# A change to a kernel

A Trainium2 kernel in raw Bass. Each change is traced through the code before it is run; then its result is given, and at the end why.

## The inputs

The reference program's inputs, by name, type and shape:

~~~text
L0_attn_x: float32 [2, 1024, 128]
L0_attn_w_down_q: float32 [64, 128]
L0_attn_w_down_kv: float32 [64, 128]
L0_attn_w_up_q: float32 [1024, 64]
L0_attn_w_up_k: float32 [1024, 64]
L0_attn_w_up_v: float32 [1024, 64]
L0_attn_w_out: float32 [128, 1024]
L0_attn_ln_scale: float32 [128]
L0_attn_ln_bias: float32 [128]
L0_ffn_gate_w: float32 [128, 8]
L0_ffn_gate_b: float32 [8]
L0_ffn_w1: float32 [8, 128, 512]
L0_ffn_b1: float32 [8, 512]
L0_ffn_w2: float32 [8, 512, 128]
L0_ffn_b2: float32 [8, 128]
L0_c: float32 [2, 128]
L0_wmod: float32 [128, 768]
~~~

## The kernel

This version passes the check below. Parts that the changes do not touch are left out, as marked.

~~~python
from contextlib import ExitStack
import numpy as np
import concourse.bass as bass
from concourse import mybir
ALU = mybir.AluOpType
ACT = mybir.ActivationFunctionType
AX = mybir.AxisListType
F32 = mybir.dt.float32
F32R = mybir.dt.float32r
I32 = mybir.dt.int32
P = 128
B, S, D = 2, 1024, 128
H, DH, LAT = 16, 64, 64
NT = B * S // P
TB = S // P
HP = H // 2
NPAIR = B * HP
HALF = 512
QUART = 256
NSTEP = 2 * TB
NGRP = NSTEP // 2
NMAX = 2 * TB
E, F = 8, 512
NSL = TB + E - 1
GS = 3
NG = B * NSL // GS
NA = NG // B
WROW = 2 * F + F // P + D
PARTS = [(0, 4), (4, 8), (8, 12), (12, 15), (15, 16)]
EPS = 1e-5
SCALE = 0.125
UNITS = [(1, 0), (1, 1), (0, 0), (1, 2), (1, 3), (0, 1), (0, 2), (0, 3)]
WIDE_UNITS = [(1, 0), (0, 0), (1, 1), (0, 1)]
def ge(eng, sem, value):
    if value > 0:
        eng.wait_ge(sem, value)
def build(nc, t, out):
    ctx = ExitStack()
    with ctx:
        def sb(name, shape, dt=F32):
            return ctx.enter_context(nc.sbuf_tensor(name, shape, dt))
        def pb(name, shape=(P, HALF), dt=F32):
            return ctx.enter_context(nc.psum_tensor(name, list(shape), dt))
        def sem(name):
            return ctx.enter_context(nc.semaphore(name))
        x_sb = sb("x_sb", [P, NT, D])
        h0 = sb("h0", [P, NT, D])
        hn = sb("hn", [P, NT, D])
        hT = sb("hT", [P, B * S])
# ... lines 50 to 52 left out
        ident = sb("ident", [P, P])
        ones = sb("ones", [P, 64])
# ... lines 55 to 59 left out
        mod = sb("mod", [P, B, 6, D])
        lns = sb("lns", [P, 2])
        bst = sb("bst", [P, NT, 6])
        mv = sb("mv", [P, NT, 2])
        sd = sb("sd", [P, 2, NT])
        shift = sb("shift", [P, TB])
        rot = sb("rot", [P, 2, S])
# ... lines 67 to 78 left out
        probs = sb("probs", [P, 4, 2, HALF])
        acc = sb("acc", [P, 3, 2, HALF])
        mx = sb("mx", [P, 2, 2, TB])
        nm = sb("nm", [P, 2, 2, 4], F32R)
# ... lines 83 to 88 stand in the diff
        w_first = sb("w_first", [P, WROW])
        moe = sb("moe", [P, 4 * GS + 2, D])
# ... lines 91 to 95 left out
        flat = lambda a: a.rearrange("p a n -> p (a n)")
        p_flat = probs[:].rearrange("p s h n -> p (s h n)")
# ... lines 98 to 102 left out
        turn_b = [h2T[:, n * HALF:(n + 1) * HALF] for n in range(2)] + [rr[:, 1, :], acc[:, 2, 1, :]]
        latent_raw = [moe[:].rearrange("p a d -> p (a d)")[64:128, n * HALF:(n + 1) * HALF] for n in range(3)]
# ... lines 105 to 112 stand in the diff
        b2_sb = [x[:, WROW - D:WROW] for x in wb]
        xs = moe[:, 0:2 * GS, :].rearrange("p (g t) d -> p g t d", g=2)
        ys = moe[:, 2 * GS:4 * GS, :].rearrange("p (g t) d -> p g t d", g=2)
# ... lines 116 to 118 left out
        gw_sb = sb("gw_sb", [P, E])
        gb_sb = sb("gb_sb", [P, E])
        zero = sb("zero", [P, D])
        tri = sb("tri", [P, P])
        ones_sq = sb("ones_sq", [P, P])
        half_neg = sb("half_neg", [P, TB])
# ... lines 125 to 129 left out
        cn = sb("cn", [P, 6, E])
# ... lines 131 to 134 left out
        ps_s = pb("ps_s", (P, 4, HALF))
        ps_m = pb("ps_m", (P, 2, HALF))
        ps_o = pb("ps_o")
        ps_x = pb("ps_x")
        signals = {
# ... lines 140 to 182 left out
            "max_row": "both heads' maxima of half the queries, negated (vector)",
            "scores": "both heads' scores of a step, less the maximum (tensor)",
# ... lines 185 to 201 stand in the diff
            "logits": "biased, less their maximum (vector)",
            "logit_exp": "their exponentials (scalar)",
            "counts": "running counts of the experts' tokens (vector)",
            "counts_before": "summed over partitions (tensor)",
            "weighted": "a batch's tokens times their score (vector)",
            "slots": "first a batch's slots, then its tiles' experts (vector)",
            "slots_T": "a tile of slots transposed (tensor)",
            "slots_in": "and in SBUF (scalar, then vector)",
            "hidden_product": "a tile's hidden layer (tensor)",
# ... lines 211 to 217 stand in the diff
        c_in, wmod_in, lns_in, down_in, rot_in, vo_in, gatew_in = [
# ... lines 219 to 222 left out
        den_cols_in, inv_out, inv_in = sem("den_cols_in"), sem("inv_out"), sem("inv_in")
# ... lines 224 to 229 left out
        block = ctx.enter_context(nc.Block())
        LAST = NPAIR - 1
        def n_step(p, st):
            return NSTEP * p + st + 1
# ... lines 234 to 245 stand in the diff
            return p + 1 + (half if p == LAST else 0)
        def buf(p, half):
            return 2 if half else p % 2
        def quarter(j):
            return slice(32 * j, 32 * j + 32)
# ... lines 251 to 256 left out
        def lowers(q):
            return (s["pool_lower"], 4) if q == 1 else (s["lower"], all_units(q))
        def all_units(q):
            return n_unit(q, 3 if q < 2 else 7)
# ... lines 261 to 273 left out
        def max_tile(n):
# ... lines 275 to 281 stand in the diff
        V_BANK = [ps_m[:, 0, :], ps_m[:, 0, :]]
# ... lines 283 to 288 stand in the diff
        def _(pe):
# ... lines 290 to 354 left out
            def score(p, st):
                half, kt = divmod(st, TB)
                if st == 0:
                    pe.wait_ge(*lowers(p))
# ... lines 359 to 368 stand in the diff
                    nc.tensor.matmul(bank[h], k_hi[rows(h), p % 3, kc], q_hi[rows(h), p % 3, qc], start=True, stop=False)
# ... lines 370 to 376 left out
            def pv(p, st):
# ... lines 378 to 384 left out
                ins.then_inc(s["sums"], 1)
            def denominators(p, bank):
                for half in range(2):
                    wait_adds(pe, p, TB * half + TB - 1)
                    for h in range(2):
# ... lines 390 to 401 stand in the diff
                    pe.wait_ge(s["g_gated"], p // HP + 1)
                for n in range(4):
                    ins = nc.tensor.matmul(bank[:, n * P:(n + 1) * P], ou[:, buf(p, half), n * P:(n + 1) * P],
                                           g_all[:, p // HP, p % HP, :], start=True, stop=True)
                ins.then_inc(s["out_product"], 1)
# ... lines 407 to 422 left out
            for n in range(NMAX):
# ... lines 424 to 434 left out
                if n == 14:
# ... lines 436 to 458 stand in the diff
                        maxima(p + 1, 2 * g)
                    score(p, 2 * g)
# ... lines 461 to 474 stand in the diff
                        if n >= 0:
# ... lines 476 to 495 stand in the diff
                    pe.wait_ge(group_in[g % 2], 16 * (k // (2 * GS) + 1))
                ge(pe, s["slots_in"], k)
                nc.tensor.transpose(ps_s[:, 2, 0:P], xs[:, g % 2, i % GS, :], ident[:]).then_inc(s["slots_T"], 1)
# ... lines 499 to 506 left out
            def down_e(i, k):
                pe.wait_ge(s["hidden"], k + 1)
# ... lines 509 to 515 stand in the diff
                    slots_T(0, k0)
                for i in range(2 * GS):
                    up_e(i, k0 + i)
                    if i < 2 * GS - 1 or follow:
                        slots_T((i + 1) % (2 * GS), k0 + i + 1)
                    if i or k0:
# ... lines 522 to 537 stand in the diff
        @block.scalar
        def _(act):
            act.wait_ge(c_in, 16)
            nc.scalar.activation(c_e[:, 0, :], c_col[:], ACT.Exp, scale=-1.0).then_inc(s["cond_exp"], 1)
            def root(n):
                act.wait_ge(s["var_ready"], n)
                ts = slice(0, TB) if n <= 2 else slice(TB, NT)
# ... lines 545 to 579 left out
            def upper(q, u):
                w, c = unit_columns(q, u)
                act.wait_ge(s["rotated"], n_unit(q, u))
                if q >= 3:
                    act.wait_ge(s["scores"], n_step(q - 3, NSTEP - 1))
                nc.scalar.copy(hi_of[w][:, q % 3, c], unit_banks(q, u)[0]).then_inc(s["upper"], 1)
            def expo(p, st):
                act.wait_ge(s["scores"], n_step(p, st))
# ... lines 588 to 603 stand in the diff
            for n in range(4):
# ... lines 605 to 633 left out
            for n in range(4, 8):
# ... lines 635 to 653 stand in the diff
                        upper(p + 2, g - 1)
                    expo(p, 2 * g)
                    expo(p, 2 * g + 1)
                    if g == 0 and p > 0:
# ... lines 658 to 668 stand in the diff
                for c in range(4):
                    ins = nc.scalar.activation(hid[i % 2][:, c * P:(c + 1) * P], ps_s[:, i % 2, c * P:(c + 1) * P], ACT.Relu,
                                               bias=b1_sb[i][:, c:c + 1])
# ... lines 672 to 676 left out
            def y_out(i, k):
                act.wait_ge(s["y_product"], k + 1)
                ge(act, group_out[i // GS], 16 * (k // (2 * GS)))
                nc.scalar.copy(ys[:, i // GS, i % GS, :], ps_s[:, 3, 0:D]).then_inc(s["y_copied"], 1)
            slots_out(0, 0)
            for k in range(NA * GS):
                if k + 1 < NA * GS:
                    slots_out((k + 1) % (2 * GS), k + 1)
# ... lines 685 to 692 stand in the diff
                if k == NA * GS:
                    y_out((k - 1) % (2 * GS), k - 1)
        @block.gpsimd
        def _(pool):
# ... lines 697 to 725 left out
            def wide(b, m):
                return mod[:, b, m:m + 1, :].to_broadcast([P, TB, D])
# ... lines 728 to 780 left out
            gated(0)
# ... lines 782 to 799 stand in the diff
                pool.wait_ge(s["weighted"], b + 1)
# ... lines 801 to 812 stand in the diff
                        pool.wait_ge(s["added"], n_add(p - 1, NSTEP - 1))
                        latent_lower(p + 3)
                        pool.wait_ge(s["latent_lo"], p + 4)
                    if st == 0 and p < 4:
# ... lines 817 to 834 stand in the diff
                    pool.wait_ge(group_out[n], 16 * ((groups + 1 - n) // 2))
                for k in range(b * TB, (b + 1) * TB):
                    nc.gpsimd.indirect_dma_start(out=yg[:, k, :], out_offset=None, in_=ys_dram[b],
                                                 in_offset=bass.IndirectOffsetOnAxis(ap=slot[:, k:k + 1], axis=0)
                                                 ).then_inc(gathered[[k < n1 for _, n1 in PARTS].index(True)], 16)
        @block.vector
        def _(dve):
            seq = [0]
            V = nc.vector
            def then(ins):
                seq[0] += 1
                ins.then_inc(s["vector_step"], 1)
                dve.wait_ge(s["vector_step"], seq[0])
            V.memset(ones[:], 1.0)
            V.memset(one_row[:].bitcast(F32), 0.0)
# ... lines 850 to 855 stand in the diff
# ... lines 856 to 859 left out
                ts = slice(tiles[0], tiles[-1] + 1)
                V.tensor_scalar_add(sd[:, 0, ts], mv[:, ts, 1], EPS).then_inc(s["var_ready"], 1)
            def inverse(tiles, n):
# ... lines 863 to 915 left out
                V.tensor_tensor(straight, straight, part, ALU.add).then_inc(s["rotated"], 1)
# ... lines 917 to 956 left out
            for n in range(8, NMAX):
# ... lines 958 to 968 stand in the diff
            def out_add(p, half, bank):
                dve.wait_ge(s["out_product"], n_part(p, half))
                if p % HP == 0 and half == 0:
                    dve.wait_ge(s["residual"], 2 * (p // HP) + 2)
# ... lines 973 to 1009 stand in the diff
            by_exp = lambda a: a.rearrange("p (e t) -> p e t", e=E)
            def judge(b):
                r = [by_tok(rt[b][:, n, :]) for n in range(8)]
                dve.wait_ge(s["logit_product"], b + 1)
# ... lines 1014 to 1020 stand in the diff
                r = [by_tok(rt[b][:, n, :]) for n in range(8)]
# ... lines 1022 to 1050 left out
            def scaled(b):
                for k in range(b * TB, (b + 1) * TB):
                    ins = V.tensor_scalar(xw[:, k, :], h2[:, k, :], rs[:, 10, k - b * TB:k - b * TB + 1], None, ALU.mult)
                ins.then_inc(s["weighted"], 1)
# ... lines 1055 to 1061 stand in the diff
                then(V.tensor_tensor_scan(cn[:, 3, :], ones_sq[:, 0:E], cn[:, 2, :], 0.0, ALU.mult, ALU.add))
                then(V.tensor_tensor(cn[:, 4, :], cn[:, 3, :], cn[:, 2, :], ALU.subtract))
                then(V.scalar_tensor_tensor(out=cn[:, 5, :], in0=cn[:, 4, :], scalar=float(P), in1=cn[:, 0, :],
                                            op0=ALU.mult, op1=ALU.add))
                then(V.tensor_tensor(by_exp(at), by_exp(count), cn[:, 5, :].unsqueeze(2).to_broadcast([P, E, TB]), ALU.add))
                then(V.tensor_tensor(at, at, one_hot, ALU.mult))
                then(V.reduce_sum(rs[:, 0, :], at.rearrange("p (e t) -> p t e", e=E), AX.X))
                V.tensor_scalar_add(slot[:, b * TB:(b + 1) * TB], rs[:, 0, :], -1.0).then_inc(s["slots"], 1)
                then(V.tensor_tensor(cmp3[:], cn[:, 3, :].unsqueeze(2).to_broadcast([P, E, NSL]),
                                     tix[:].unsqueeze(1).to_broadcast([P, E, NSL]), ALU.is_le))
                then(V.reduce_sum(tcount[:], cmp3[:].rearrange("p e t -> p t e"), AX.X))
                V.tensor_scalar(eid[:, b * NSL:(b + 1) * NSL], tcount[:], float(E - 1), None, ALU.min).then_inc(s["slots"], 1)
# ... lines 1074 to 1082 stand in the diff
                    q, u = (p + 2, g - 1) if g else (p + 1, NGRP - 1)
                    if 2 <= q <= LAST:
                        lower(q, u)
                    if p < LAST:
                        reduce_max(p + 1, 2 * g + 1)
                        if g % 4 == 3:
# ... lines 1089 to 1135 stand in the diff
            find_slots(1)
            def slots_out(i, k):
                dve.wait_ge(s["slots_T"], k + 1)
# ... lines 1139 to 1143 left out
                V.tensor_tensor(ys[:, i // GS, i % GS, :], ps_s[:, 3, 0:D], b2_sb[i], ALU.add).then_inc(s["y_copied"], 1)
            def tiles(k0, first, i0=0):
                slots_out(i0, k0 + i0)
                for i in range(i0, 2 * GS):
                    if i < 2 * GS - 1:
                        slots_out(i + 1, k0 + i + 1)
                    if i > i0 or not first:
                        y_out((i - 1) % (2 * GS), k0 + i - 1)
# ... lines 1152 to 1162 left out
        def _(sp):
# ... lines 1164 to 1166 left out
            def max_rows(q, half):
# ... lines 1168 to 1170 left out
                for h in range(2):
                    for n in range(4):
                        row = neg_row[64 * h:64 * h + 1, q % 2, half * HALF + n * P:half * HALF + (n + 1) * P]
                        sp.dma_start(row.bitcast(F32), nm[:, half, h, n:n + 1].bitcast(F32)).then_inc(row_placed[half], 16)
            def den_cols(p, halves):
                sp.wait_ge(s["den_read"], n_den(p))
# ... lines 1177 to 1183 stand in the diff
                some = slice(halves[0], halves[-1] + 1)
                sp.dma_start(rd_dram[some].rearrange("a h (p f) -> p (a h) f", f=4),
                             rc[:, some, :, :].rearrange("p a h f -> p (a h) f")).then_inc(inv_out, 16)
            def inv_spread(p, halves):
                sp.wait_ge(inv_out, 16 * (p + 1))
                for half in halves:
                    for h in range(2):
                        sp.dma_start(rr[64 * h:64 * h + 64, half, :],
                                     rd_dram[half, h:h + 1, :].to_broadcast([64, HALF])).then_inc(inv_in, 16)
# ... lines 1193 to 1220 left out
            for p in range(NPAIR):
# ... lines 1222 to 1226 left out
                if p < LAST:
# ... lines 1228 to 1245 stand in the diff
                b = g // NA
                return dram[b][(g - b * NA) * (GS * P):(g - b * NA + 1) * (GS * P), :].rearrange("(t p) d -> p t d", p=P)
            def slots_in(g, par):
                ge(sp, s["slots_T"], GS * (g - 1))
# ... lines 1250 to 1256 stand in the diff
                slots_in(g, par)
# ... lines 1258 to 1315 left out
~~~

## The check

Each version is built for the chip and then run in the instruction-level simulator with its race detector on. The run must end, and the outputs must be finite and agree with the reference within bounds. A version can fail by a data race, a semaphore race, a deadlock, NaN or inf, wrong values, a read of memory that it has not written, or a refusal by the build. The simulator fills memory that was never written with NaN and refuses most reads of bytes that still belong to an earlier tile.

## Change 1, to the kernel above

~~~diff
--- before.py
+++ after.py
@@ -83,6 +83,8 @@
         den = sb("den", [P, HALF])
         denc = sb("denc", [P, 2, 2, 4])
         rc = sb("rc", [P, 2, 2, 4])
+        rc_col = sb("rc_col", [P, 2, 8])
+        head_row = sb("head_row", [P, 2])
         rr = sb("rr", [P, 2, HALF])
         ou = sb("ou", [P, 3, HALF])
         h2T = sb("h2T", [P, S])
@@ -105,8 +107,9 @@
         latent_raw.append(rt_sb[:].rearrange("p a d -> p (a d)")[64:128, 0:HALF])
         g_all = hT[:].rearrange("p (b j d) -> p b j d", b=B, d=D)
         h2, xw, yg = hn, h0, hn
-        wb = ([w_first[:], flat(rot[:])[:, 0:WROW]] + [p_flat[:, n * WROW:(n + 1) * WROW] for n in range(3)]
-              + [hT[:, 0:WROW]])
+        wb = ([w_first[:], flat(rot[:])[:, 0:WROW]]
+              + [acc[:].rearrange("p b h n -> p (b h n)")[:, n * WROW:(n + 1) * WROW] for n in range(2)]
+              + [p_flat[:, n * WROW:(n + 1) * WROW] for n in range(2)])
         w1_sb = [x[:, 0:F] for x in wb]
         w2_sb = [x[:, F:2 * F] for x in wb]
         b1_sb = [x[:, 2 * F:2 * F + F // P] for x in wb]
@@ -185,17 +188,20 @@
             "probs": "their probabilities (scalar)",
             "sums": "values times a step's probabilities, both heads (tensor)",
             "added": "a step is in the sums of probabilities (gpsimd)",
-            "added_last": "the same for head 1 of the last pair's second half (vector)",
             "den_product": "a pair's denominators; half of the last pair's (tensor)",
-            "den_read": "and read (scalar, the last half vector)",
+            "den_read": "and read (scalar)",
+            "den_columns": "half of the last pair's, queries on partitions (tensor)",
             "inverses": "denominators inverted (vector)",
             "sums_copied": "latent sums of half a pair are in SBUF (scalar)",
             "divided": "and divided (vector)",
             "out_product": "half a pair's share of the output (tensor)",
             "out_added": "and added to x (vector)",
-            "var2_ready": "variances after the attention (vector)",
-            "inv2_ready": "their inverse roots (gpsimd)",
-            "norm2": "a batch's second block input (vector)",
+            "var2_ready": "variances of batch 0's sums, then of batch 1's by halves (vector)",
+            "inv2_step": "a step of batch 0's inverse roots (gpsimd)",
+            "inv2_ready": "the inverse roots, batch 0's with their shifts (gpsimd)",
+            "norm2_rows": "batch 0's sums normalised (scalar)",
+            "norm2_scaled": "and scaled (gpsimd)",
+            "norm2": "second block input: batch 0's (gpsimd), then batch 1's by halves (vector)",
             "norm2_T": "half of it transposed (tensor)",
             "norm2_features": "and in SBUF (scalar)",
             "logit_product": "a batch's logits (tensor)",
@@ -211,7 +217,6 @@
             "hidden": "with bias and relu (scalar)",
             "y_product": "a tile's outputs (tensor)",
             "y_copied": "and in SBUF (scalar, then vector with b2)",
-            "y_biased": "b2 added to them (gpsimd)",
             "done": "a part of the result (vector)",
         }
         s = {n: sem("s_" + n) for n in signals}
@@ -234,12 +239,8 @@
         def n_add(p, st):
             half, kt = divmod(st, TB)
             return 2 * (TB - 1) * p + (TB - 1) * half + max(kt, 1)
-        def n_add_last(st):
-            return max(st - TB, 1)
         def wait_adds(eng, p, st):
             eng.wait_ge(s["added"], n_add(p, st))
-            if p == LAST and st >= TB:
-                eng.wait_ge(s["added_last"], n_add_last(st))
         def n_part(p, half):
             return 2 * p + half + 1
         def n_den(p, half=0):
@@ -275,7 +276,7 @@
             return 4 * (n // TB) + n % TB // 2, n % 2
         def rows(h):
             return slice(64 * h, 64 * h + 64)
-        T_H2, T_CN = 6, 9
+        T_FEAT, T_LOG, T_CN = (0, 2), 3, 7
         T_BANK = [ps_s[:, 0, :], ps_s[:, 1, :], ps_m[:, 0, :], ps_m[:, 1, :]]
         C_BANK = [ps_s[:, 2, :], ps_s[:, 3, :], ps_s[:, 0, :], ps_s[:, 1, :],
                   ps_m[:, 0, :], ps_m[:, 1, :], ps_o[:], ps_x[:]]
@@ -283,6 +284,9 @@
         U_BANKS = [(ps_s[:, 0, :], ps_s[:, 1, :]), (ps_s[:, 2, :], ps_s[:, 3, :]), (ps_m[:, 0, :], ps_m[:, 1, :]), (ps_o[:], ps_x[:])]
         def unit_banks(q, u):
             return U_BANKS[u] if q < 2 else (ps_x[:, 0:QUART], ps_x[:, QUART:HALF])
+        last_banks = [(ps_m[:, 0, :], ps_x[:]), (ps_x[:], ps_m[:, 1, :])]
+        logit_bank = [ps_x[:], ps_m[:, 0, :]]
+        count_bank = [ps_x[:], ps_m[:, 1, :]]
         def max_banks(q, n):
             return ps_s[:, 2 * (n % 2):2 * (n % 2) + 2, :] if q == 0 else ps_m[:]
         @block.tensor
@@ -359,10 +363,12 @@
                 ge(pe, s["probs"], n_step(p, st) - 2)
                 if kt == 0:
                     pe.wait_ge(row_placed[half], 128 * (p + 1))
-                if p > 0 and st == 3:
+                if p > 0 and st == (5 if p == LAST else 3):
                     pe.wait_ge(s["den_read"], n_den(p - 1))
-                if p > 0 and st in (11, 15):
+                if 0 < p < LAST and st in (11, 15):
                     pe.wait_ge(s["out_added"], n_part(p - 1, st == 15))
+                if p == LAST and st == 13:
+                    pe.wait_ge(s["out_added"], n_part(p - 1, 0))
                 kc, qc = slice(kt * P, (kt + 1) * P), slice(half * HALF, (half + 1) * HALF)
                 bank = [ps_s[:, 2 * (st % 2) + h, :] for h in range(2)]
                 for h in range(2):
@@ -390,12 +396,32 @@
                         ins = nc.tensor.matmul(bank[quarter(2 * half + h), :], ones[:, 0:32], acc[:, buf(p, half), h, :],
                                                start=True, stop=True)
                 ins.then_inc(s["den_product"], 1)
-            def last_denominators(half, bank):
-                wait_adds(pe, LAST, TB * half + TB - 1)
-                for h in range(2):
-                    ins = nc.tensor.matmul(bank[64 * h:64 * h + 64, :], ones[:], acc[:, buf(LAST, half), h, :],
+            def den_steps(st):
+                half, kt = divmod(st, TB)
+                for n in range(2):
+                    for h in range(2):
+                        ins = nc.tensor.matmul(ps_m[quarter(2 * h + n), half, :], ones[:, 0:32], probs[:, (st + n) % 4, h, :],
+                                               start=(kt == 0), stop=(kt == TB - 2))
+                if kt == TB - 2:
+                    ins.then_inc(s["den_product"], 1)
+            def den_columns(half):
+                pe.wait_ge(s["den_read"], n_den(LAST, half))
+                ge(pe, s["out_added"], n_part(LAST, 0) if half else 0)
+                for n in range(4):
+                    ins = nc.tensor.matmul(ps_m[:, 0, 2 * n:2 * n + 2], den[:, n * P:(n + 1) * P], head_row[:],
                                            start=True, stop=True)
-                ins.then_inc(s["den_product"], 1)
+                ins.then_inc(s["den_columns"], 1)
+            def last_outputs(half):
+                pe.wait_ge(s["sums_copied"], n_part(LAST, half))
+                if half == 0:
+                    pe.wait_ge(s["inverses"], n_den(LAST, 0))
+                pe.wait_ge(s["out_added"], n_part(LAST, half) - 1)
+                for n in range(4):
+                    for h in range(2):
+                        ins = nc.tensor.matmul(last_banks[half][h][:, n * P:(n + 1) * P],
+                                               ou[rows(h), buf(LAST, half), n * P:(n + 1) * P],
+                                               g_all[rows(h), LAST // HP, LAST % HP, :], start=True, stop=True)
+                ins.then_inc(s["out_product"], 1)
             def outputs(p, half, bank):
                 pe.wait_ge(s["divided"], n_part(p, half))
                 if p % HP == 0 and half == 0:
@@ -436,23 +462,26 @@
                     pe.wait_ge(s["latent_copied"], 2)
                     values(1)
             pe.wait_ge(s["values"], 2)
-            def h2_features(b):
-                pe.wait_ge(s["norm2"], b + 1)
-                for g in range(2):
-                    for n in range(4):
-                        ins = nc.tensor.transpose(ps_m[:, g, n * P:(n + 1) * P], h2[:, TB * b + 4 * g + n, :], ident[:])
-                    ins.then_inc(s["norm2_T"], 1)
+            def h2_features(b, g):
+                pe.wait_ge(s["norm2"], g + 2 if b else 1)
+                bank = ps_m[:, g, :] if b else ps_x[:]
+                if b == 0:
+                    pe.wait_ge(*lowers(LAST))
+                    ge(pe, s["norm2_features"], g)
+                for n in range(4):
+                    ins = nc.tensor.transpose(bank[:, n * P:(n + 1) * P], h2[:, TB * b + 4 * g + n, :], ident[:])
+                ins.then_inc(s["norm2_T"], 1)
             def logits(b):
                 pe.wait_ge(s["norm2_features"], 2 * b + 2)
                 for n in range(TB):
-                    ins = nc.tensor.matmul(ps_m[:, 0, n * E:(n + 1) * E], h2T[:, n * P:(n + 1) * P], gw_sb[:],
+                    ins = nc.tensor.matmul(logit_bank[b][:, n * E:(n + 1) * E], h2T[:, n * P:(n + 1) * P], gw_sb[:],
                                            start=True, stop=True)
                 ins.then_inc(s["logit_product"], 1)
             def counts_before(b):
                 pe.wait_ge(s["counts"], b + 1)
                 last_tile = rt[b][:, 9, :].rearrange("p (e t) -> p e t", e=E)[:, :, TB - 1]
-                nc.tensor.matmul(ps_m[:, 1, 0:E], tri[:], last_tile, start=True, stop=True)
-                nc.tensor.matmul(ps_m[:, 1, E:2 * E], ones_sq[:], last_tile, start=True, stop=True).then_inc(s["counts_before"], 1)
+                nc.tensor.matmul(count_bank[b][:, 0:E], tri[:], last_tile, start=True, stop=True)
+                nc.tensor.matmul(count_bank[b][:, E:2 * E], ones_sq[:], last_tile, start=True, stop=True).then_inc(s["counts_before"], 1)
             for p in range(NPAIR):
                 for g in range(NGRP):
                     if p < LAST:
@@ -461,14 +490,16 @@
                     score(p, 2 * g + 1)
                     if p < LAST:
                         maxima(p + 1, 2 * g + 1)
-                    if p == LAST:
-                        if g == 0:
-                            pe.wait_ge(s["max_reduced"], NMAX * NPAIR)
-                            h2_features(0)
-                        if g == 1:
+                    if p == LAST - 1:
+                        if g in (1, 2):
+                            h2_features(0, g - 1)
+                        if g == 3:
                             logits(0)
-                        if g == 4:
-                            counts_before(0)
+                    if p == LAST and g == 1:
+                        pe.wait_ge(s["max_reduced"], NMAX * NPAIR)
+                    if p == LAST and g > 0:
+                        pe.wait_ge(s["probs"], n_step(p, 2 * g - 1))
+                        den_steps(2 * g - 2)
                     if p + 2 <= LAST:
                         up(p + 2, g)
                     for n in (2 * g - 2, 2 * g - 1):
@@ -476,20 +507,33 @@
                             pv(p, n)
                         elif p > 0:
                             pv(p - 1, NSTEP + n)
-                    if p > 0 and g in (0, 4, 6):
-                        pe.wait_ge(s["probs"], n_step(p, 2 * g + 1))
-                    if p > 0 and g == 0:
-                        denominators(p - 1, ps_s[:, 2, :])
-                    if p > 0 and g == 4:
-                        outputs(p - 1, 0, ps_s[:, 3, :])
-                    if p > 0 and g == 6:
-                        outputs(p - 1, 1, ps_s[:, 3, :])
-                    if g == 5 and p == LAST:
-                        last_denominators(0, ps_x[:])
+                    if p == LAST:
+                        if g == 3:
+                            counts_before(0)
+                        if g in (1, 5):
+                            pe.wait_ge(s["probs"], n_step(p, 2 * g + 1))
+                        if g == 1:
+                            denominators(p - 1, ps_s[:, 2, :])
+                        if g == 5:
+                            outputs(p - 1, 0, ps_s[:, 3, :])
+                            outputs(p - 1, 1, ps_x[:])
+                            den_columns(0)
+                        if g == 6:
+                            last_outputs(0)
+                    elif p > 0:
+                        if g in (0, 4, 6):
+                            pe.wait_ge(s["probs"], n_step(p, 2 * g + 1))
+                        if g == 0:
+                            denominators(p - 1, ps_s[:, 2, :])
+                        if g == 4:
+                            outputs(p - 1, 0, ps_s[:, 3, :])
+                        if g == 6:
+                            outputs(p - 1, 1, ps_s[:, 3, :])
+            pe.wait_ge(s["probs"], NSTEP * NPAIR)
+            den_steps(NSTEP - 2)
             pv(LAST, NSTEP - 2)
             pv(LAST, NSTEP - 1)
-            pe.wait_ge(s["den_read"], n_den(LAST))
-            last_denominators(1, ps_x[:])
+            den_columns(1)
             def slots_T(i, k):
                 g = i // GS
                 if i % GS == 0:
@@ -509,7 +553,9 @@
                 ge(pe, s["y_copied"], k)
                 for c in range(4):
                     ins = nc.tensor.matmul(ps_s[:, 3, 0:D], hid[i % 2][:, c * P:(c + 1) * P],
-                                           w2_sb[i][:, c * P:(c + 1) * P], start=(c == 0), stop=(c == 3))
+                                           w2_sb[i][:, c * P:(c + 1) * P], start=(c == 0), stop=(c == 3 and k >= NA * GS))
+                if k < NA * GS:
+                    ins = nc.tensor.matmul(ps_s[:, 3, 0:D], ones_sq[0:1, :], b2_sb[i][0:1, :], start=False, stop=True)
                 ins.then_inc(s["y_product"], 1)
             def tiles(k0, lead=True, follow=True, between={}):
                 if lead:
@@ -522,16 +568,11 @@
                         down_e((i - 1) % (2 * GS), k0 + i - 1)
                     if i in between:
                         between[i]()
-            pe.wait_ge(s["probs"], NSTEP * NPAIR)
-            pe.wait_ge(s["out_added"], n_part(LAST, 0) - 1)
-            pe.wait_ge(s["den_read"], n_den(LAST, 1))
-            outputs(LAST, 0, ps_x[:])
-            def last_outputs():
-                pe.wait_ge(s["out_added"], n_part(LAST, 0))
-                outputs(LAST, 1, ps_x[:])
-            tiles(0, between={0: last_outputs})
-            tiles(2 * GS, lead=False, between={T_H2 - 2 * GS: lambda: (h2_features(1), logits(1)),
-                                               T_CN - 2 * GS: lambda: counts_before(1)})
+            slots_T(0, 0)
+            last_outputs(1)
+            tiles(0, lead=False, between={T_FEAT[0]: lambda: h2_features(1, 0), T_FEAT[1]: lambda: h2_features(1, 1),
+                                          T_LOG: lambda: logits(1)})
+            tiles(2 * GS, lead=False, between={T_CN - 2 * GS: lambda: counts_before(1)})
             for g2 in range(2, NG // 2):
                 tiles(g2 * (2 * GS), lead=g2 > 2, follow=False)
             down_e(2 * GS - 1, NG * GS - 1)
@@ -588,16 +629,18 @@
                 n = n_step(p, st) - 4
                 if n > 0:
                     act.wait_ge(s["sums"], n)
-                    wait_adds(act, *divmod(n - 1, NSTEP))
+                    if n <= NSTEP * LAST:
+                        wait_adds(act, *divmod(n - 1, NSTEP))
                 nc.scalar.activation(probs[:, st % 4, :, :], ps_s[:, 2 * (st % 2):2 * (st % 2) + 2, :], ACT.Exp,
                                      scale=SCALE).then_inc(s["probs"], 1)
             def o_out(p, half):
                 act.wait_ge(s["sums"], NSTEP * p + TB * half + TB)
                 ge(act, s["out_product"], n_part(p, half) - (2 if half else 4))
                 nc.scalar.copy(ou[:, buf(p, half), :], ps_o[:]).then_inc(s["sums_copied"], 1)
-            def den_out(p, bank):
-                act.wait_ge(s["den_product"], n_den(p))
+            def den_out(p, bank, half=0):
+                act.wait_ge(s["den_product"], n_den(p, half))
                 ge(act, den_cols_in, 64 * p)
+                ge(act, s["den_columns"], half)
                 nc.scalar.copy(den[:], bank).then_inc(s["den_read"], 1)
             features(0)
             features(1)
@@ -635,19 +678,24 @@
                 latent_upper(n)
             upper_1(3)
             values_out(1)
-            def h2T_out(b):
-                for g in range(2):
-                    act.wait_ge(s["norm2_T"], 2 * b + g + 1)
-                    nc.scalar.copy(h2T[:, g * HALF:(g + 1) * HALF], ps_m[:, g, :]).then_inc(s["norm2_features"], 1)
+            def h2_rows(tiles):
+                act.wait_ge(s["inv2_ready"], 1)
+                for k in tiles:
+                    ins = nc.scalar.activation(h2[:, k, :], x_sb[:, k, :], ACT.Identity, bias=shift[:, k:k + 1],
+                                               scale=sd[:, 0, k:k + 1])
+                ins.then_inc(s["norm2_rows"], 1)
+            def h2T_out(b, g):
+                act.wait_ge(s["norm2_T"], 2 * b + g + 1)
+                nc.scalar.copy(h2T[:, g * HALF:(g + 1) * HALF], ps_m[:, g, :] if b else ps_x[:]).then_inc(s["norm2_features"], 1)
             def exp_logits(b):
                 act.wait_ge(s["logits"], b + 1)
                 nc.scalar.activation(rt[b][:, 1, :], rt[b][:, 0, :], ACT.Exp).then_inc(s["logit_exp"], 1)
             for p in range(NPAIR):
                 for g in range(NGRP):
-                    if g == 1 and p > 0:
+                    if p > 0 and g == (2 if p == LAST else 1):
                         den_out(p - 1, ps_s[:, 2, :])
-                    if g == 6 and p == LAST:
-                        den_out(p, ps_x[:])
+                    if g == 5 and p == LAST:
+                        den_out(p, ps_m[:, 0, :])
                     if g == 0 and 2 <= p + 1 <= LAST:
                         upper(p + 1, NGRP - 1)
                     if g > 0 and p + 2 <= LAST:
@@ -658,11 +706,14 @@
                         o_out(p - 1, 1)
                     if g == 4:
                         o_out(p, 0)
-                    if p == LAST:
-                        if g == 0:
-                            h2T_out(0)
-                        if g == 1:
-                            exp_logits(0)
+                    if p == HP + 2 and g in (3, 4, 5, 6):
+                        h2_rows(range(2 * g - 6, 2 * g - 4))
+                    if p == LAST - 1 and g in (1, 2):
+                        h2T_out(0, g - 1)
+                    if p == LAST and g == 0:
+                        exp_logits(0)
+            den_out(LAST, ps_m[:, 1, :], 1)
+            o_out(LAST, 1)
             def hidden(i, k):
                 act.wait_ge(s["hidden_product"], k + 1)
                 ge(act, s["y_product"], k - 1)
@@ -685,8 +736,9 @@
                 hidden(k % (2 * GS), k)
                 if k:
                     y_out((k - 1) % (2 * GS), k - 1)
-                if k == T_H2:
-                    h2T_out(1)
+                if k in T_FEAT:
+                    h2T_out(1, T_FEAT.index(k))
+                if k == T_LOG:
                     exp_logits(1)
             for k in range(NA * GS, NG * GS):
                 hidden(k % (2 * GS), k)
@@ -782,18 +834,35 @@
             def add(p, st):
                 half, kt = divmod(st, TB)
                 pool.wait_ge(s["probs"], n_step(p, st))
-                heads = slice(0, 1) if p == LAST and half else slice(0, 2)
                 if kt == 1:
-                    first = probs[:, (st - 1) % 4, heads, :]
+                    first = probs[:, (st - 1) % 4, :, :]
                     ge(pool, s["den_product"], n_den(p + half - 2))
                 else:
-                    first = acc[:, buf(p, half), heads, :]
+                    first = acc[:, buf(p, half), :, :]
                     pool.wait_ge(s["added"], n_add(p, st) - 1)
-                V.tensor_tensor(acc[:, buf(p, half), heads, :], first, probs[:, st % 4, heads, :], ALU.add).then_inc(s["added"], 1)
-            def inverse_root(b):
-                v = sd[:, 0, b * TB:(b + 1) * TB]
-                pool.wait_ge(s["var2_ready"], b + 1)
-                V.tensor_tensor(v, v, half_neg[:], ALU.pow).then_inc(s["inv2_ready"], 1)
+                V.tensor_tensor(acc[:, buf(p, half), :, :], first, probs[:, st % 4, :, :], ALU.add).then_inc(s["added"], 1)
+            def inverse_root_0():
+                v = sd[:, 0, 0:TB]
+                step = s["inv2_step"]
+                pool.wait_ge(s["var2_ready"], 1)
+                V.tensor_scalar_add(v, mv[:, 0:TB, 1], EPS).then_inc(step, 1)
+                pool.wait_ge(step, 1)
+                V.tensor_tensor(v, v, half_neg[:], ALU.pow).then_inc(step, 1)
+                pool.wait_ge(step, 2)
+                V.tensor_tensor(shift[:], mv[:, 0:TB, 0], v, ALU.mult).then_inc(step, 1)
+                pool.wait_ge(step, 3)
+                V.tensor_tensor(shift[:], zero[:, 0:TB], shift[:], ALU.subtract).then_inc(s["inv2_ready"], 1)
+            def modulate_2(step):
+                hb = h2[:, 0:TB, :]
+                if step == 0:
+                    pool.wait_ge(s["norm2_rows"], 4)
+                else:
+                    pool.wait_ge(s["norm2_scaled"], 1)
+                V.tensor_tensor(hb, hb, wide(0, 4 - step), (ALU.mult, ALU.add)[step]).then_inc(s[("norm2_scaled", "norm2")[step]], 1)
+            def inverse_root(half):
+                v = sd[:, 0, TB + 4 * half:TB + 4 * half + 4]
+                pool.wait_ge(s["var2_ready"], half + 2)
+                V.tensor_tensor(v, v, half_neg[:, 0:4], ALU.pow).then_inc(s["inv2_ready"], 1)
             def scatter(b):
                 pool.wait_ge(zeros_out, 16 * B)
                 pool.wait_ge(s["slots"], 2 * b + 1)
@@ -801,12 +870,14 @@
                 for k in range(b * TB, (b + 1) * TB):
                     nc.gpsimd.indirect_dma_start(out=xs_dram[b], out_offset=bass.IndirectOffsetOnAxis(ap=slot[:, k:k + 1], axis=0),
                                                  in_=xw[:, k, :], in_offset=None).then_inc(scattered, 16)
-            for p in range(NPAIR):
+            for p in range(LAST):
                 for st in range(NSTEP):
                     if st % TB:
                         add(p, st)
-                    if p == LAST - 1 and st == 9:
-                        inverse_root(0)
+                    if st == 0 and p == HP + 2:
+                        inverse_root_0()
+                    if st == 0 and p in (HP + 3, HP + 4):
+                        modulate_2(p - HP - 3)
                     if st == TB and p + 3 <= LAST:
                         split(p + 3)
                     if st == 0 and 1 <= p <= 4:
@@ -817,18 +888,10 @@
                         residual(p // 2, p % 2)
                     if st == 0 and p == 4:
                         gated(1)
-            def add_b2(k):
-                i = k % (2 * GS)
-                pool.wait_ge(s["y_copied"], k + 1)
-                y = ys[:, i // GS, i % GS, :]
-                V.tensor_tensor(y, y, b2_sb[i], ALU.add).then_inc(s["y_biased"], 1)
             scatter(0)
-            for k in range(NA * GS):
-                add_b2(k)
-                if k == 1:
-                    inverse_root(1)
-                if k == T_CN:
-                    scatter(1)
+            inverse_root(0)
+            inverse_root(1)
+            scatter(1)
             for b in range(B):
                 groups = NG // B * (b + 1)
                 for n in range(2):
@@ -850,6 +913,9 @@
             then(V.memset(neg_row[:].bitcast(F32), 0.0))
             V.memset(one_row[0:1, :].bitcast(F32), 1.0)
             V.memset(one_row[64:65, :].bitcast(F32), 1.0).then_inc(s["constants"], 1)
+            then(V.memset(head_row[:], 0.0))
+            for n in range(4):
+                V.memset(head_row[32 * n:32 * n + 1, n // 2:n // 2 + 1], 1.0)
             def statistics(src, tiles):
                 for k in tiles:
                     ins = V.bn_stats(bst[:, k, :], src[:, k, :])
@@ -958,11 +1024,10 @@
                 reduce_max(0, n)
             neg_max(0, 1)
             def recip(p):
-                halves = slice(0, 1 if p == LAST else 2)
-                dve.wait_ge(den_cols_in, 64 * p + (32 if p == LAST else 64))
-                V.reciprocal(rc[:, halves, :, :], denc[:, halves, :, :]).then_inc(s["inverses"], 1)
+                dve.wait_ge(den_cols_in, 64 * p + 64)
+                V.reciprocal(rc[:], denc[:]).then_inc(s["inverses"], 1)
             def divide(p, half):
-                dve.wait_ge(inv_in, 64 * p + (32 if p == LAST else 64))
+                dve.wait_ge(inv_in, 64 * p + 64)
                 dve.wait_ge(s["sums_copied"], 2 * p + half + 1)
                 o = ou[:, buf(p, half), :]
                 V.tensor_tensor(o, o, rr[:, half, :], ALU.mult).then_inc(s["divided"], 1)
@@ -973,37 +1038,47 @@
                 k = (p // HP) * TB + 4 * half
                 xt = x_sb[:, k:k + 4, :]
                 V.tensor_tensor(xt, xt, bank.rearrange("p (t d) -> p t d", d=D), ALU.add).then_inc(s["out_added"], 1)
-            def add_head1(st):
-                half, kt = divmod(st, TB)
-                dve.wait_ge(s["probs"], n_step(LAST, st))
-                if kt == 1:
-                    first = probs[:, (st - 1) % 4, 1, :]
-                    dve.wait_ge(s["den_product"], n_den(LAST - 1))
-                else:
-                    first = acc[:, buf(LAST, half), 1, :]
-                    dve.wait_ge(s["added_last"], n_add_last(st) - 1)
-                V.tensor_tensor(acc[:, buf(LAST, half), 1, :], first, probs[:, st % 4, 1, :], ALU.add).then_inc(s["added_last"], 1)
+            def recip_last(half):
+                dve.wait_ge(s["den_columns"], half + 1)
+                V.reciprocal(rc_col[:, half, :], ps_m[:, 0, 0:8]).then_inc(s["inverses"], 1)
+            def out_add_last(half):
+                dve.wait_ge(s["out_product"], n_part(LAST, half))
+                dve.wait_ge(s["inverses"], n_den(LAST, half))
+                for h in range(2):
+                    for n in range(4):
+                        xt = x_sb[:, TB + 4 * half + n, :]
+                        ins = V.scalar_tensor_tensor(out=xt, in0=last_banks[half][h][:, n * P:(n + 1) * P],
+                                                     scalar=rc_col[:, half, 2 * n + h:2 * n + h + 1], in1=xt,
+                                                     op0=ALU.mult, op1=ALU.add)
+                    if h == 0:
+                        then(ins)
+                ins.then_inc(s["out_added"], 1)
+                dve.wait_ge(s["out_added"], n_part(LAST, half))
             def block_stats(tiles):
                 for k in tiles:
                     ins = V.bn_stats(bst[:, k, :], x_sb[:, k, :])
                 then(ins)
-            def block_norm(b):
-                tiles, ts = range(b * TB, (b + 1) * TB), slice(b * TB, (b + 1) * TB)
+            def block_norm(tiles):
                 for k in tiles:
                     ins = V.bn_aggr(mv[:, k, :], bst[:, k, :])
+                if tiles[0] < TB:
+                    ins.then_inc(s["var2_ready"], 1)
+                    return
                 then(ins)
+                ts = slice(tiles[0], tiles[-1] + 1)
                 V.tensor_scalar_add(sd[:, 0, ts], mv[:, ts, 1], EPS).then_inc(s["var2_ready"], 1)
-            def block_out(b):
-                ts = slice(b * TB, (b + 1) * TB)
-                wide = lambda m: mod[:, b, m:m + 1, :].to_broadcast([P, TB, D])
-                dve.wait_ge(s["inv2_ready"], b + 1)
-                for k in range(b * TB, (b + 1) * TB):
+            def block_out(half):
+                tiles = T1[4 * half:4 * half + 4]
+                ts = slice(tiles[0], tiles[-1] + 1)
+                wide = lambda m: mod[:, 1, m:m + 1, :].to_broadcast([P, 4, D])
+                dve.wait_ge(s["inv2_ready"], half + 2)
+                for k in tiles:
                     ins = V.tensor_scalar(h2[:, k, :], x_sb[:, k, :], mv[:, k, 0:1], sd[:, 0, k:k + 1],
                                           ALU.subtract, ALU.mult)
                 then(ins)
                 then(V.tensor_tensor(h2[:, ts, :], h2[:, ts, :], wide(4), ALU.mult))
                 V.tensor_tensor(h2[:, ts, :], h2[:, ts, :], wide(3), ALU.add).then_inc(s["norm2"], 1)
-                dve.wait_ge(s["norm2"], b + 1)
+                dve.wait_ge(s["norm2"], half + 2)
             tok = lambda a: a.unsqueeze(2).to_broadcast([P, TB, E])
             row = lambda a: a.unsqueeze(1).to_broadcast([P, TB, E])
             by_tok = lambda a: a.rearrange("p (t e) -> p t e", e=E)
@@ -1014,7 +1089,7 @@
                 if b == 0:
                     dve.wait_ge(gatew_in, 32)
                     dve.wait_ge(s["tables"], 2)
-                then(V.tensor_tensor(r[2], by_tok(ps_m[:, 0, 0:TB * E]), row(gb_sb[:]), ALU.add))
+                then(V.tensor_tensor(r[2], by_tok(logit_bank[b][:, 0:TB * E]), row(gb_sb[:]), ALU.add))
                 then(V.reduce_max(rs[:, 0, :], r[2], AX.X))
                 V.tensor_tensor(r[0], r[2], tok(rs[:, 0, :]), ALU.subtract).then_inc(s["logits"], 1)
             def choose(b):
@@ -1055,7 +1130,7 @@
             def find_slots(b):
                 one_hot, count, at = rt[b][:, 8, :], rt[b][:, 9, :], rt[b][:, 10, :]
                 dve.wait_ge(s["counts_before"], b + 1)
-                then(V.tensor_copy(cn[:, 0:2, :].rearrange("p a e -> p (a e)"), ps_m[:, 1, 0:2 * E]))
+                then(V.tensor_copy(cn[:, 0:2, :].rearrange("p a e -> p (a e)"), count_bank[b][:, 0:2 * E]))
                 then(V.tensor_tensor(cmp3[:, :, 0:TB], cn[:, 1, :].unsqueeze(2).to_broadcast([P, E, TB]),
                                      thr[:].unsqueeze(1).to_broadcast([P, E, TB]), ALU.is_gt))
                 then(V.reduce_sum(cn[:, 2, :], cmp3[:, :, 0:TB], AX.X))
@@ -1074,9 +1149,9 @@
                 dve.wait_ge(s["slots"], 2 * b + 2)
             for p in range(NPAIR):
                 for g in range(NGRP):
-                    if g == 5 and p >= 1:
+                    if g == 5 and 1 <= p < LAST:
                         out_add(p - 1, 0, ps_s[:, 3, :])
-                    if g == 7 and p >= 1:
+                    if g == 7 and 1 <= p < LAST:
                         out_add(p - 1, 1, ps_s[:, 3, :])
                     if p < LAST:
                         reduce_max(p + 1, 2 * g)
@@ -1089,47 +1164,36 @@
                             neg_max(p + 1, g // 4)
                     if p + 2 <= LAST:
                         turn(p + 2, g)
-                    if p > 0:
+                    if 0 < p < LAST:
                         if g == 1:
                             recip(p - 1)
                         if g == 3:
                             divide(p - 1, 0)
                         if g == 5:
                             divide(p - 1, 1)
-                    if p == LAST - 1:
-                        if g == 3:
-                            block_stats(T0)
-                            block_norm(0)
-                        if g == 7:
-                            block_out(0)
-                    if p == LAST:
-                        if g >= 4:
-                            if g > 4:
-                                add_head1(2 * g)
-                            add_head1(2 * g + 1)
-                        if g == 1:
-                            judge(0)
-                        if g == 2:
-                            choose(0)
-                        if g == 3:
-                            scaled(0)
-                        if g == 5:
-                            find_slots(0)
-                        if g == 7:
-                            recip(p)
+                    if p == HP + 1:
+                        if g in (2, 4):
+                            block_stats(T0[2 * g - 4:2 * g])
+                        if g == 6:
+                            block_norm(T0)
             p = LAST
-            divide(p, 0)
-            dve.wait_ge(s["den_product"], n_den(p, 1))
-            V.reciprocal(rr[:, 1, :], ps_x[:]).then_inc(s["den_read"], 1)
-            dve.wait_ge(s["den_read"], n_den(p, 1))
-            dve.wait_ge(s["sums"], NSTEP * NPAIR)
-            V.tensor_tensor(ou[:, buf(p, 1), :], ps_o[:], rr[:, 1, :], ALU.mult).then_inc(s["divided"], 1)
+            judge(0)
+            choose(0)
+            recip(p - 1)
+            scaled(0)
+            find_slots(0)
+            divide(p - 1, 0)
+            divide(p - 1, 1)
+            out_add(p - 1, 0, ps_s[:, 3, :])
+            out_add(p - 1, 1, ps_x[:])
+            recip_last(0)
             for half in range(2):
-                out_add(p, half, ps_x[:])
-                dve.wait_ge(s["out_added"], n_part(p, half))
+                out_add_last(half)
                 block_stats(T1[4 * half:4 * half + 4])
-            block_norm(1)
-            block_out(1)
+                block_norm(T1[4 * half:4 * half + 4])
+                block_out(half)
+                if half == 0:
+                    recip_last(1)
             judge(1)
             choose(1)
             scaled(1)
@@ -1177,7 +1241,7 @@
                 ge(sp, s["inverses"], p)
                 for half in halves:
                     for h in range(2):
-                        j = 64 * h if p == LAST else 32 * (2 * half + h)
+                        j = 32 * (2 * half + h)
                         sp.dma_start(denc[:, half, h, :], den[j:j + 1, :]).then_inc(den_cols_in, 16)
             def inv_rows(p, halves):
                 sp.wait_ge(s["inverses"], p + 1)
@@ -1228,18 +1292,15 @@
                     max_rows(p + 1, 0)
                 if p + 4 <= LAST:
                     weights(p + 4)
-            den_cols(LAST, (0,))
-            inv_rows(LAST, (0,))
-            inv_spread(LAST, (0,))
             def expert_data(g, par, i):
                 k = g * GS + i
-                by_pool = g - 2 < NA
+                if k == 0:
+                    sp.wait_ge(s["rotated"], all_units(LAST))
                 if k == 2:
+                    sp.wait_ge(s["den_product"], n_den(LAST - 1))
+                if k == 4:
                     sp.wait_ge(s["sums"], NSTEP * NPAIR)
-                    wait_adds(sp, LAST, NSTEP - 1)
-                if k == 5:
-                    sp.wait_ge(s["out_product"], n_part(LAST, 1))
-                ge(sp, s["y_biased" if by_pool else "y_copied"], k - 2 * GS + 1)
+                ge(sp, s["y_copied"], k - 2 * GS + 1)
                 e = sp.value_load(eid[0:1, k:k + 1], min_val=0, max_val=E - 1)
                 sp.dma_start(wb[par * GS + i], t["experts"][e]).then_inc(expert_in[par * GS + i], 16)
             def slot_rows(dram, g):
@@ -1250,7 +1311,7 @@
                 sp.wait_ge(scattered, 16 * TB * (g // NA + 1))
                 sp.dma_start(xs[:, par, :, :], slot_rows(xs_dram, g)).then_inc(group_in[par], 16)
             def store(g, par):
-                sp.wait_ge(s["y_biased" if g < NA else "y_copied"], GS * (g + 1))
+                sp.wait_ge(s["y_copied"], GS * (g + 1))
                 sp.dma_start(slot_rows(ys_dram, g), ys[:, par, :, :]).then_inc(group_out[par], 16)
             def group(g, par):
                 expert_data(g, par, 0)
~~~

### Trace

**Step 1. Hunks in order.**
- Buffers: `rc_col` [P,2,8] and `head_row` [P,2] are added, 72 bytes a partition.
- `wb`: entries 2 and 3 move to `acc`, 4 and 5 to `probs`. `hT` is no longer used.
- Signals: `added_last` and `y_biased` go. `den_columns`, `inv2_step`, `norm2_rows` and `norm2_scaled` arrive.
- Helpers: `n_add_last` goes. `last_banks`, `logit_bank` and `count_bank` name ps_m 0, ps_m 1 and ps_x.
- Tensor: score waits, `den_steps`, `den_columns`, `last_outputs`, per-half `h2_features`, a new LAST schedule, b2 through a one-row matmul, a new tail.
- Scalar: the `expo` wait, `den_out` by half, `h2_rows`, `h2T_out` by half.
- Gpsimd: batch 0's roots and modulation, two half roots, adds only for p < LAST.
- Vector: `head_row` memsets, `recip_last`, `out_add_last`, half-batch norms, a new tail.
- Sync: the last pair's inverse DMAs go; expert waits change.

**Step 2. `wb` sizes and waits.** WROW = 1024 + 4 + 128 = 1156. Two rows take 2312 of `acc`'s 3072 elements and of `probs`' 4096. Is `acc` free at k = 2? `sp.wait_ge(s["den_product"], n_den(LAST - 1))` follows the last matmuls that read `acc`, and those waited for the adds. `probs` at k = 4 waits for all `sums`; `den_steps(NSTEP - 2)` precedes the last `pv` on the tensor queue, and matmuls complete in order. Both are free.

**Step 3. `head_row` and the denominators.** Rows 0 and 32 get column 0, rows 64 and 96 column 1. `den_steps` writes `quarter(2 * h + n)`, so head 0 lies in quadrants 0 and 1, head 1 in 2 and 3. The matmul with `head_row` gives query-by-head sums at columns 2n and 2n+1, matching `rc_col[:, half, 2 * n + h...]`. The accumulation groups sit in separate quadrants of one bank, and the Trainium skill's PSUM page calls such groups independent. Values agree.

**Step 4. Does `expo` still protect `probs`?** At LAST, step 4, n = 16·15 + 1 and the adds wait is dropped. `sums` reaching n means pv(LAST, 0) is done. At g = 1, `den_steps(0)` is issued before pv 0 and 1, so it is done too. Steps 0 to 3 have n ≤ 240 and keep `wait_adds`. Safe.

**Step 5. Batch 0's second norm.** out_add(7, 1) runs at p = 8, g = 7, and the stats at p = 9, g = 2 and 4. The score of p = 8, step 15 waits for that add, and later maxima that the vector engine waits on follow it. `var2_ready` reaches 1 at p = 9, g = 6. The pool makes roots at p = 10; scalar writes rows at g = 3 to 6, giving `norm2_rows` = 4. The pool modulates at p = 11 and 12, giving `norm2` = 1. Tensor needs that at p = 14, g = 1. No cycle. `wait_ge(*lowers(LAST))` orders ps_x after the projections.

**Step 6. Can LAST deadlock?**
- Scalar at g = 0 waits for judge(0), reachable once the vector engine leaves p = 14.
- Tensor at g = 1 makes den_product 15. Scalar at g = 2 reads it before expo 4, and score 5 waits for that.
- counts_before(0) at g = 3 needs choose(0), which needs only the g = 0 exponentials.
- At g = 4, `den_steps(6)` gives den_product 16. Scalar at g = 5 gives den_read 16, then `den_columns(0)`, `recip_last(0)` with inverses 16, and last_outputs(0) at g = 6.
- `den_cols_in` for den_out(LAST) needs 960 = 15·64, which pairs 0 to 14 supply.

These waits are all reachable.

**Step 7. Bank reuse for half 0.** `den_columns(0)` writes ps_m bank 0, columns 0 to 7; `recip_last(0)` reads them. last_outputs(0) overwrites bank 0, and has `pe.wait_ge(s["inverses"], n_den(LAST, 0))`. That line closes it. The two heads come from different row tiles but go to ps_m 0 and ps_x, so no two row tiles share a bank.

**Step 8. Bank reuse for half 1.** `den_columns(1)` waits for out_added 31, so out_add_last(0) has finished with bank 0, then writes ps_m[:, 0, 0:8]. The reader is `V.reciprocal(rc_col[:, half, :], ps_m[:, 0, 0:8])` in recip_last(1). Who next writes bank 0, and does it wait for that read?

last_outputs(1) takes ps_x and ps_m bank 1, and skips the inverses wait through `if half == 0:`. Next on the tensor queue is `tiles(0, ...)` with `T_FEAT[0]` = 0: after tile 0's `up_e` and slots_T(1, 1), it calls h2_features(1, 0). For b = 1 the bank is `ps_m[:, g, :]`, here bank 0, with four transposes over columns 0 to 511. Its only wait is `pe.wait_ge(s["norm2"], g + 2 if b else 1)`, value 2.

The vector tail for half 0 runs out_add_last(0), block_stats, block_norm, block_out(0), and only then `if half == 0: recip_last(1)`. block_out(0) ends with the instruction that raises `norm2` to 2. So the signal that releases the transposes is given before the reciprocal is issued.

**Step 9. Could another wait order them?** Inverses 17 comes from recip_last(1); the printed tensor code never waits for it. The `den_columns` count orders the matmul before the read, the opposite direction. out_product, sums_copied and out_added 31 all precede or ignore the read. `slots_T` waits on group_in and slots_in; slots_in for these early tiles comes from scalar. `group_in` descends from find_slots(0), far earlier on the vector queue. Lines 499 to 506 of `up_e` are left out; the listed signals for a first tile are expert data and copied slots, and no listed vector signal falls between recip_last(1) and norm2 = 3. h2_features(1, 1) waits for norm2 3, but touches bank 1 and comes later. The hole stays open.

**Step 10. Timing.** When `norm2` reaches 2, the vector engine passes its own wait and starts the reciprocal while tensor may start transposes into the same bytes. The Trainium skill's PSUM page says that tensor writes and vector reads on one bank and quadrant are not arbitrated, and raise a collision. If tensor wins, the inverses come from transposed features.

**Step 11. Remaining places.** In b2's matmul, `ones_sq[0:1, :]` with a one-row operand has K = 1 and closes the accumulation with `stop=True`. `norm2` is raised by pool, then vector, ordered through the batch 0 logits. The pool reaches inverse_root(0) after scatter(0), whose slots precede it on the vector queue. No further fault found.

**Step 12. Weighing.** The arithmetic and the semaphore counts hold, and no deadlock appears. The unordered pair is recip_last(1)'s read of ps_m bank 0 and h2_features(1, 0)'s write of it. It exists on every schedule for a detector that follows orderings. The forecast is a data race in PSUM.

Verdict before the run: it fails with a data race (chance of passing: 6 in 100).

### Result

The version failed with a data race.

~~~text
PsumBankConflict: PSUM bank conflict (core 0): PE WRITE(ps_m) and the earlier DVE READ(ps_m) both use PSUM bank 4, partitions 0-31, and nothing orders them: the earlier instruction is DVE instruction #1032 and engine PE is only synchronized with DVE instructions through #1031.
Prior Instruction I-10893 : DVE Reciprocal wait:S[s_den_columns]>=2 out=[dt.float32@rc_col_set+8:[[16, 128], [1, 8]]] in=[dt.float32@ps_m_set:[[1024, 128], [1, 8]]]  update:S[s_inverses]++1
Current Instruction I-5384 :  PE Matmult wait:S[s_norm2]>=2 out=[dt.float32@ps_m_set:[[1024, 128], [1, 128]]] in=[dt.float32@ident_set:[[128, 128], [1, 128]], dt.float32@hn_set+1024:[[2048, 128], [1, 128]]] start_tensor_calc=True stop_tensor_calc=True is_transpose=True tile_size=(128, 128) tile_position=(0, 0) 
  Fil
~~~

## Trying a fix

Steps 8 to 10 found this: PE's transpose, waiting on `s_norm2` >= 2, overwrites `ps_m` bank 4, the kernel's bank 0. DVE's Reciprocal #1032 reads it; PE is synchronized only through #1031. The message is cut after "Fil". The transposes need a wait for `inverses` 17.

~~~diff
--- before.py
+++ after.py
@@ -465,4 +465,6 @@
             def h2_features(b, g):
                 pe.wait_ge(s["norm2"], g + 2 if b else 1)
+                if b:
+                    pe.wait_ge(s["inverses"], n_den(LAST, 1))
                 bank = ps_m[:, g, :] if b else ps_x[:]
                 if b == 0:
~~~

Fifteen `recip` calls and two `recip_last` calls bring `inverses` to 17, which is `n_den(LAST, 1)`, so the transposes follow the read. `recip_last(1)` needs only `den_columns` 2, issued earlier on the tensor queue, and `norm2` 2, so no cycle appears. No memory is added. The later reuses of banks 0 and 1 have waits in the printed code. The remaining risk is a fault in the tail that the stop hid. Chance of passing: 84 in 100.

The patched version passed the check.

The patched version passed in the simulator (not run on a chip), which confirms the missing order and that the wait makes no cycle. The patch cures the fault. `if b:` also puts the wait into `h2_features(1, 1)`, where it is already met and adds no order. By the printed code, issuing `recip_last(1)` between `out_add_last(0)` and `block_out(0)` would also order the pair (not run).

## Why change 1 failed

The rule comes from the Trainium skill's PSUM page: a tensor write and a vector read of one bank and quadrant must be ordered; on a chip an overlap raises `PSUM_COLLISION` and mostly corrupts the read, so the race is real there too (not run). Before the change, the last pair's denominators lay in `ps_x`, while batch 1's transposes wrote `ps_m`; the scalar engine read the first half's, and the vector engine read the second half's before `block_out(1)` raised the `norm2` count that released those transposes.

The trace in hindsight. Step 8 decided it, and the run bore it out.

One phrase in step 9 is false: "no listed vector signal falls between recip_last(1) and norm2 = 3". There `out_add_last(1)` raises `out_added` to 32 and `block_norm` raises `var2_ready` to 3. Neither is waited for by printed tensor code before the transposes, so the finding stands.

Step 9 also rested on the left-out lines of `up_e`; the failing run settles that no wait there ordered the pair. The counts 241 (step 4's 16·15 + 1), 960, 15, 16, 17 and 31 recount correctly. The one-row b2 matmul of step 11 is supported by the patched version, which keeps those lines and passed.

To carry over. When a PSUM bank is reused, find the last read of it by another engine and check that the next writer waits, directly or through a chain of waits, for a signal raised by that read or by a later compute instruction or drain on the reader's queue. A signal raised by an instruction before the read does not order the pair.
